# A change to a kernel

A Trainium2 kernel in Tile for eight cores. Each change is traced through the code before it is run; then its result is given, and at the end why.

## The inputs

From the reference program:

~~~python
kernel_name = 'mk_adj_resnorm_d2_adj_256_4a4ca0'
~~~

The reference program's inputs, by name, type and shape, before any split over the cores:

~~~text
x: bfloat16 [64, 256, 256]
adj: bfloat16 [64, 256, 256]
L0_gnn_W: bfloat16 [256, 256]
L0_gnn_b: bfloat16 [256]
L0_gnn_alpha: bfloat16 [1]
L1_gnn_w_se: bfloat16 [3, 256]
L1_gnn_b_se: bfloat16 [3]
L1_gnn_conv1_w: bfloat16 [256, 256, 1]
L1_gnn_bn1_g: bfloat16 [256]
L1_gnn_bn1_b: bfloat16 [256]
L1_gnn_bn1_m: bfloat16 [256]
L1_gnn_bn1_v: bfloat16 [256]
L1_gnn_conv2_w: bfloat16 [256, 256, 17]
L1_gnn_bn2_g: bfloat16 [256]
L1_gnn_bn2_b: bfloat16 [256]
L1_gnn_bn2_m: bfloat16 [256]
L1_gnn_bn2_v: bfloat16 [256]
L1_gnn_w_msg: bfloat16 [256, 256]
L1_gnn_b_msg: bfloat16 [256]
L1_gnn_w_ih: bfloat16 [768, 512]
L1_gnn_b_ih: bfloat16 [768]
L1_gnn_w_hh: bfloat16 [768, 256]
L1_gnn_b_hh: bfloat16 [768]
~~~

## The kernel

This version passes the check below.

~~~python
from concourse import mybir
import concourse.bass as bass
from concourse.libnrt import CoreAddress, get_dma_mask_from_physical, logical_to_physical_core_id
from concourse.masks import make_identity
BF = mybir.dt.bfloat16
F32 = mybir.dt.float32
ALU = mybir.AluOpType
ACT = mybir.ActivationFunctionType
AX = mybir.AxisListType
def input_shard_spec():
    ax = ("core_a", "core_b", "hbm")
    return {"x": (ax, None, None), "adj": (ax, None, None), "L1_gnn_conv2_w": (None, "hbm", None)}
def chip_cores(arm):
    first = arm.logical - arm.logical % 8
    return [logical_to_physical_core_id(first + r, arm.node_id_4, trn_type="TRN2") for r in range(8)]
def kernel(tc, ins, outs):
    nc = tc.nc
    V, S, G, T = nc.vector, nc.scalar, nc.gpsimd, nc.tensor
    out = outs[0]
    NB = 8
    from contextlib import ExitStack
    with ExitStack() as es:
        cp = es.enter_context(tc.tile_pool(name="const", bufs=1))
        bp = es.enter_context(tc.tile_pool(name="big", bufs=1))
        op = es.enter_context(tc.tile_pool(name="over", bufs=1))
        wp = es.enter_context(tc.tile_pool(name="wqp", bufs=1))
        sh = es.enter_context(tc.tile_pool(name="shared", bufs=1))
        wk = es.enter_context(tc.tile_pool(name="work", bufs=2))
        sp = es.enter_context(tc.tile_pool(name="small", bufs=3))
        ps = es.enter_context(tc.tile_pool(name="ps", bufs=4, space=bass.MemoryType.PSUM))
        pc = es.enter_context(tc.tile_pool(name="pc", bufs=2, space=bass.MemoryType.PSUM))
        pst = es.enter_context(tc.tile_pool(name="pst", bufs=2, space=bass.MemoryType.PSUM))
        def pbank(shape):
            return ps.tile(shape, F32, name="pb", tag="pb")
        def cbank(shape):
            return pc.tile(shape, F32, name="pc", tag="pc")
        def pbt(shape):
            return pst.tile(shape, BF, name="pt", tag="pt")
        pid = nc.sync.partition_id()
        x_sb = op.tile([128, 16, 256], BF, name="x_sb", offset=0)
        adj_sb = op.tile([128, 16, 256], BF, name="adj_sb", offset=8192)
        def load_pair(g):
            for eng, dst, src in ((nc.sync, adj_sb, ins["adj"]), (nc.scalar, x_sb, ins["x"])):
                eng.dma_start(
                    out=dst[:, 4 * g : 4 * g + 4, :].rearrange("p (b t) m -> p b (t m)", t=2),
                    in_=src[2 * g : 2 * g + 2].rearrange("b (p t) m -> p b (t m)", t=2),
                )
        load_pair(0)
        W_raw = sh.tile([128, 2, 256], BF, name="W_raw", offset=0)
        w1_raw = sh.tile([128, 2, 256], BF, name="w1_raw", offset=1024)
        wm_raw = sh.tile([128, 2, 256], BF, name="wm_raw", offset=2048)
        whh_raw = sh.tile([128, 6, 256], BF, name="whh_raw", offset=3072)
        wih_raw = sh.tile([128, 6, 512], BF, name="wih_raw", offset=6144)
        w2_raw = sh.tile([128, 2, 128 * 17], BF, name="w2_raw", offset=12288)
        al_b = cp.tile([128, 1], BF, name="al_b")
        nc.sync.dma_start(out=al_b[:], in_=ins["L0_gnn_alpha"][:].partition_broadcast(128))
        nc.sync.dma_start(out=W_raw[:], in_=ins["L0_gnn_W"].rearrange("(c p) f -> p c f", p=128))
        b_bc = cp.tile([128, 256], BF, name="b_bc")
        nc.scalar.dma_start(out=b_bc[:], in_=ins["L0_gnn_b"][:].partition_broadcast(128))
        v2row = cp.tile([4, 128], BF, name="v2row")
        for i, nm in enumerate(("bn2_g", "bn2_v")):
            nc.sync.dma_start(out=v2row[2 * i : 2 * i + 2, :], in_=ins["L1_gnn_" + nm].rearrange("(c p) -> c p", p=128))
        load_pair(1)
        nw = 127 * 17 + 5
        nc.sync.dma_start(
            out=w2_raw[:, :, 0:nw],
            in_=ins["L1_gnn_conv2_w"].rearrange("(c p) f k -> p c (f k)", p=128)[:, :, bass.ds((pid // 2) * 4, nw)],
        )
        load_pair(2)
        nc.sync.dma_start(out=wm_raw[:], in_=ins["L1_gnn_w_msg"].rearrange("(c p) f -> p c f", p=128))
        nc.sync.dma_start(out=w1_raw[:], in_=ins["L1_gnn_conv1_w"].rearrange("(c p) f o -> p c (f o)", p=128))
        ident = cp.tile([128, 128], BF, name="ident")
        make_identity(nc, ident[:])
        ones_r = cp.tile([1, 128], BF, name="ones_r")
        V.memset(ones_r[:], 1.0)
        ones_c = cp.tile([128, 1], BF, name="ones_c")
        V.memset(ones_c[:], 1.0)
        mhalf = cp.tile([128, 4], F32, name="mhalf")
        V.memset(mhalf[:], -0.5)
        vrow = cp.tile([32, 128], BF, name="vrow")
        V.memset(vrow[:], 0.0)
        nc.sync.dma_start(
            out=adj_sb[:, 12:16, :].rearrange("p (b t) m -> p b (t m)", t=2),
            in_=ins["adj"][6:8].rearrange("b (p t) m -> p b (t m)", t=2),
        )
        nc.sync.dma_start(
            out=x_sb[:, 12:16, :].rearrange("p (b t) m -> p b (t m)", t=2),
            in_=ins["x"][6:8].rearrange("b (p t) m -> p b (t m)", t=2),
        )
        vo = {}
        r0 = 0
        for nm, c in (
            ("bn1_g", 2),
            ("bn2_g", 2),
            ("bn1_b", 2),
            ("bn2_b", 2),
            ("bn1_m", 2),
            ("bn2_m", 2),
            ("bn1_v", 2),
            ("bn2_v", 2),
            ("b_ih", 6),
            ("b_hh", 6),
        ):
            nc.sync.dma_start(out=vrow[r0 : r0 + c, :], in_=ins["L1_gnn_" + nm].rearrange("(c p) -> c p", p=128))
            vo[nm] = r0
            r0 += c
        wse_raw = cp.tile([3, 256], BF, name="wse_raw")
        nc.sync.dma_start(out=wse_raw[:], in_=ins["L1_gnn_w_se"][:, :])
        bm_bc = cp.tile([128, 256], BF, name="bm_bc")
        nc.sync.dma_start(out=bm_bc[:], in_=ins["L1_gnn_b_msg"][:].partition_broadcast(128))
        bm_row = cp.tile([1, 259], BF, name="bm_row")
        nc.sync.dma_start(out=bm_row[:, 256:259], in_=ins["L1_gnn_b_se"][:].unsqueeze(0))
        nc.sync.dma_start(out=whh_raw[:], in_=ins["L1_gnn_w_hh"].rearrange("(c p) f -> p c f", p=128))
        nc.sync.dma_start(out=wih_raw[:], in_=ins["L1_gnn_w_ih"].rearrange("(c p) f -> p c f", p=128))
        al = cp.tile([128, 1], F32, name="al")
        V.tensor_scalar(al[:], al_b[:], 1e-10, None, ALU.max)
        adjT = bp.tile([128, NB, 2, 256], BF, name="adjT")
        x1T = bp.tile([128, 2, NB, 256], BF, name="x1T")
        hP = bp.tile([128, 2, 2, NB, 2, 68], BF, name="hP")
        msg = bp.tile([128, 16, 256], BF, name="msg")
        nmpT = op.tile([128, NB, 2, 256], BF, name="nmpT", offset=0)
        cvT = op.tile([128, NB, 2, 256], BF, name="cvT", offset=8192)
        hPz = hP[:].rearrange("p i e b t c -> p (i e b t) c")
        G.memset(hPz[:, :, 0:2], 0.0)
        G.memset(hPz[:, :, 66:68], 0.0)
        FL = [cp.tile([128, 2, 4, 32], BF, name="FL%d" % g) for g in range(2)]
        FR = [cp.tile([128, 2, 4, 32], BF, name="FR%d" % g) for g in range(2)]
        for g in range(2):
            G.memset(FL[g][:], 0.0)
            G.memset(FR[g][:], 0.0)
            G.memset(FL[g][:, :, :, 14:16], 1.0)
            G.memset(FR[g][:, :, :, 12:14], 1.0)
        def wtrans(raw, oc_n, ic_n, nm, eng):
            t = cp.tile([128, ic_n, oc_n * 128], BF, name=nm)
            step = 2 if oc_n == 2 else 1
            for i0 in range(0, ic_n, step):
                p = pbt([128, step, oc_n * 128])
                for i in range(step):
                    ic = i0 + i
                    for oc in range(oc_n):
                        T.transpose(p[:, i, oc * 128 : oc * 128 + 128], raw[:, oc, ic * 128 : ic * 128 + 128], ident[:])
                if eng is S:
                    S.copy(out=t[:, i0 : i0 + step, :], in_=p[:])
                else:
                    V.tensor_copy(out=t[:, i0 : i0 + step, :], in_=p[:])
            return t
        def wturn(raw, ic_n, nm, oc_n=6):
            t = cp.tile([128, ic_n, oc_n * 128], BF, name=nm)
            blocks = [(ic, oc) for ic in range(ic_n) for oc in range(oc_n)]
            tf = t[:].rearrange("p i f -> p (i f)")
            for k in range(0, len(blocks), 4):
                p = cbank([128, 512])
                for j, (ic, oc) in enumerate(blocks[k : k + 4]):
                    T.matmul(
                        p[:, j * 128 : j * 128 + 128],
                        lhsT=raw[:, oc, ic * 128 : ic * 128 + 128],
                        rhs=ident2[:],
                        start=True,
                        stop=True,
                    )
                S.copy(out=tf[:, k * 128 : k * 128 + 512], in_=p[:])
            return t
        s2 = cp.tile([128, 2], F32, name="s2")
        deg = cp.tile([128, 16], F32, name="deg")
        dinv = cp.tile([128, 16], F32, name="dinv")
        sqd = cp.tile([128, 16], F32, name="sqd")
        asq = cp.tile([128, 16], F32, name="asq")
        def col(t, j):
            return t[:, j : j + 1]
        st = {g: {} for g in range(4)}
        def l0_t(g):
            pt = pbt([128, 2, 2, 256])
            for b in range(2):
                for mc in range(2):
                    for c in range(2):
                        src = adj_sb[:, 4 * g + 2 * b + c, :].rearrange("p (m t) -> p t m", t=2)[:, mc]
                        T.transpose(pt[:, b, mc, c * 128 : c * 128 + 128], src, ident[:])
            st[g]["pt"] = pt
        def l0_e(g, eng):
            dst = adjT[:, 2 * g : 2 * g + 2]
            if eng is S:
                S.copy(out=dst, in_=st[g]["pt"][:])
            else:
                V.tensor_copy(out=dst, in_=st[g]["pt"][:])
        def l0_deg(g):
            d0 = cbank([128, 4])
            for j in range(4):
                b, c = divmod(j, 2)
                for mc in range(2):
                    T.matmul(
                        d0[:, j : j + 1],
                        lhsT=adjT[:, 2 * g + b, mc, c * 128 : c * 128 + 128],
                        rhs=ones_c[:],
                        start=mc == 0,
                        stop=mc == 1,
                    )
            st["d0", g] = d0
        def l0_inv(g):
            sl = slice(4 * g, 4 * g + 4)
            d0 = sp.tile([128, 4], F32, name="d0")
            V.tensor_copy(out=d0[:], in_=st["d0", g][:])
            V.scalar_tensor_tensor(deg[:, sl], d0[:], 0.0, d0[:], ALU.is_equal, ALU.add)
            G.tensor_tensor(dinv[:, sl], deg[:, sl], mhalf[:], ALU.pow)
            V.tensor_scalar(asq[:, sl], deg[:, sl], al[:], None, ALU.mult)
        def l0_ds(g):
            sl = slice(4 * g, 4 * g + 4)
            V.tensor_tensor(sqd[:, sl], deg[:, sl], dinv[:, sl], ALU.mult)
            dS = wk.tile([128, 4, 128], BF, name="dS")
            for j in range(4):
                if g < 2:
                    S.activation(dS[:, j, :], ident[:], ACT.Copy, scale=col(sqd, 4 * g + j))
                else:
                    G.tensor_scalar(dS[:, j, :], ident[:], col(sqd, 4 * g + j), None, ALU.mult)
            st[g]["dS"] = dS
        def l0_xs(g):
            for j in range(4 * g, 4 * g + 4):
                V.tensor_scalar(x_sb[:, j, :], x_sb[:, j, :], col(dinv, j), None, ALU.mult)
        def l0_a(g, js=range(4)):
            if js[0] == 0:
                st[g]["aD"] = wk.tile([128, 4, 128], BF, name="aD", bufs=3)
            aD = st[g]["aD"]
            for j in js:
                jj = 4 * g + j
                b, c = divmod(j, 2)
                V.scalar_tensor_tensor(
                    aD[:, j, :],
                    ident[:],
                    col(asq, jj),
                    adjT[:, 2 * g + b, c, c * 128 : c * 128 + 128],
                    ALU.mult,
                    ALU.add,
                )
        def l0_xb(g):
            sl = slice(4 * g, 4 * g + 4)
            xb = wk.tile([128, 4, 256], BF, name="xb")
            (G if g else V).tensor_tensor(xb[:], x_sb[:, sl, :], b_bc[:].unsqueeze(1).broadcast_to((128, 4, 256)), ALU.add)
            st[g]["xb"] = xb
        def l0_b(g, mid=None):
            s = st[g]
            hTs = []
            for b in range(2):
                if b and mid:
                    mid()
                p = pbank([128, 2, 256])
                for fc in range(2):
                    for nb in range(2):
                        for mc in range(2):
                            rhs = (
                                s["aD"][:, 2 * b + mc, :]
                                if mc == nb
                                else adjT[:, 2 * g + b, mc, nb * 128 : nb * 128 + 128]
                            )
                            T.matmul(
                                p[:, fc, nb * 128 : nb * 128 + 128],
                                lhsT=x_sb[:, 4 * g + 2 * b + mc, fc * 128 : fc * 128 + 128],
                                rhs=rhs,
                                start=mc == 0,
                                stop=mc == 1,
                            )
                hT = wk.tile([128, 2, 256], BF, name="hT%d" % b)
                S.copy(out=hT[:], in_=p[:])
                hTs.append(hT)
            s["hTs"] = hTs
        def l0_c(g):
            s = st[g]
            hTs = s["hTs"]
            mv = sp.tile([128, 4, 2], F32, name="mv")
            pys = []
            for b in range(2):
                p = pbank([128, 2, 256])
                for c in range(2):
                    for fc in range(2):
                        T.matmul(
                            p[:, c, :],
                            lhsT=hTs[b][:, fc, c * 128 : c * 128 + 128],
                            rhs=WT[:, fc, :],
                            start=fc == 0,
                            stop=False,
                        )
                    T.matmul(
                        p[:, c, :],
                        lhsT=s["dS"][:, 2 * b + c, :],
                        rhs=s["xb"][:, 2 * b + c, :],
                        start=False,
                        stop=True,
                    )
                for c in range(2):
                    bs = sp.tile([128, 6], F32, name="bs")
                    V.bn_stats(out=bs[:], in_=p[:, c, :])
                    V.bn_aggr(out=mv[:, 2 * b + c, :], in_=bs[:])
                pys.append(p)
            s["mv"], s["pys"] = mv, pys
        def l0_rstd(g):
            s = st[g]
            mv = s["mv"]
            rstd = sp.tile([128, 4], F32, name="rstd")
            V.scalar_tensor_tensor(rstd[:], deg[:, 4 * g : 4 * g + 4], 1e-5, mv[:, :, 1], ALU.mult, ALU.add)
            G.tensor_tensor(rstd[:], rstd[:], mhalf[:], ALU.pow)
            s["rstd"] = rstd
        def l0_x1(g):
            s = st[g]
            mv, pys, rstd = s["mv"], s["pys"], s["rstd"]
            nmr = sp.tile([128, 4], F32, name="nmr")
            V.scalar_tensor_tensor(nmr[:], mv[:, :, 0], -1.0, rstd[:], ALU.mult, ALU.mult)
            x1 = wk.tile([128, 4, 256], BF, name="x1")
            for j in range(4):
                S.activation(
                    x1[:, j, :], pys[j // 2][:, j % 2, :], ACT.Identity, bias=nmr[:, j : j + 1], scale=rstd[:, j : j + 1]
                )
            s["x1"] = x1
        def l0_ln(g):
            l0_rstd(g)
            l0_x1(g)
        def l0_d(g):
            x1 = st[g]["x1"]
            pt = pbt([128, 2, 2, 256])
            for dc in range(2):
                for j in range(4):
                    T.transpose(
                        pt[:, dc, j // 2, (j % 2) * 128 : (j % 2) * 128 + 128], x1[:, j, dc * 128 : dc * 128 + 128], ident[:]
                    )
            V.tensor_copy(out=x1T[:, :, 2 * g : 2 * g + 2, :], in_=pt[:])
        def msgs(g):
            for b in range(2 * g, 2 * g + 2):
                p = pbank([128, 2, 256])
                for c in range(2):
                    for dc in range(2):
                        T.matmul(
                            p[:, c, :],
                            lhsT=x1T[:, dc, b, c * 128 : c * 128 + 128],
                            rhs=wm2[:, dc, :],
                            start=dc == 0,
                            stop=dc == 1,
                        )
                m = wk.tile([128, 2, 256], BF, name="mb")
                V.tensor_tensor(m[:], p[:], bm_bc[:].unsqueeze(1).broadcast_to((128, 2, 256)), ALU.add)
                V.tensor_scalar(msg[:, 2 * b : 2 * b + 2, :], m[:], 0.0, None, ALU.max)
        def conv1(g):
            for oc in range(2):
                p = pbank([128, 4, 64, 2])
                for ic in range(2):
                    T.matmul(
                        p[:],
                        lhsT=w1T[:, ic, oc * 128 : oc * 128 + 128],
                        rhs=x1T[:, ic, 2 * g : 2 * g + 2, :],
                        start=ic == 0,
                        stop=ic == 1,
                    )
                S.activation(
                    hP[:, oc, :, 2 * g : 2 * g + 2, :, 2:66].rearrange("p e b t c -> p (b t) c e"),
                    p[:],
                    ACT.Relu,
                    bias=t1[:, oc : oc + 1],
                    scale=s1[:, oc : oc + 1],
                )
        def adj_s(q4):
            b0 = 4 * q4
            p = pbank([128, 2, 4, 3])
            for q in range(4):
                for c in range(2):
                    for dc in range(2):
                        T.matmul(
                            p[:, c, q, :],
                            lhsT=x1T[:, dc, b0 + q, c * 128 : c * 128 + 128],
                            rhs=wse2[:, dc, :],
                            start=dc == 0,
                            stop=False,
                        )
                    T.matmul(p[:, c, q, :], lhsT=ones_r[:], rhs=bm_row[:, 256:259], start=False, stop=True)
            st["s", q4] = p
        def adj_feat(q4):
            p = st["s", q4]
            L, R = FL[q4], FR[q4]
            s = sp.tile([128, 2, 4, 3], F32, name="s")
            sq = sp.tile([128, 2, 4, 3], F32, name="sq")
            nsq = sp.tile([128, 2, 4, 1], F32, name="nsq")
            V.tensor_copy(out=s[:], in_=p[:])
            V.tensor_copy(out=R[:, :, :, 0:3], in_=s[:])
            V.tensor_tensor(R[:, :, :, 3:6], s[:], R[:, :, :, 0:3], ALU.subtract)
            V.tensor_copy(out=R[:, :, :, 6:12], in_=R[:, :, :, 0:6])
            for i in range(2):
                V.tensor_scalar(L[:, :, :, 3 * i : 3 * i + 3], R[:, :, :, 0:3], 2.0, None, ALU.mult)
                V.tensor_scalar(L[:, :, :, 6 + 3 * i : 9 + 3 * i], R[:, :, :, 3:6], 2.0, None, ALU.mult)
            V.tensor_tensor(sq[:], s[:], s[:], ALU.mult)
            V.tensor_reduce(out=nsq[:], in_=sq[:], axis=AX.X, op=ALU.add, negate=True)
            V.tensor_copy(out=L[:, :, :, 12:13], in_=nsq[:])
            V.tensor_tensor(L[:, :, :, 13:14], nsq[:], L[:, :, :, 12:13], ALU.subtract)
            V.tensor_copy(out=R[:, :, :, 14:16], in_=L[:, :, :, 12:14])
        def adj_tr(q4):
            L, R = FL[q4], FR[q4]
            pt = pbt([128, 2, 2, 128])
            for i, F in enumerate((L, R)):
                for c in range(2):
                    T.transpose(pt[:, i, c, :], F[:, c, :, :].rearrange("p b f -> p (b f)"), ident[:])
            FT = wk.tile([128, 2, 2, 128], BF, name="FT")
            V.tensor_copy(out=FT[:], in_=pt[:])
            st["FT", q4] = FT
        def adj_g(q4, qs):
            FT = st["FT", q4]
            pg = {q: pbank([128, 2, 256]) for q in qs}
            for mc in range(2):
                for q in qs:
                    rs = slice(32 * q, 32 * q + 32)
                    T.matmul(
                        pg[q][:, mc, :],
                        lhsT=FT[rs, 0, mc, :],
                        rhs=FT[rs, 1, :, :],
                        start=True,
                        stop=True,
                        tile_position=(32 * q, 0),
                    )
            for q in qs:
                A = wk.tile([128, 2, 256], BF, name="A")
                S.activation(A[:], pg[q][:], ACT.Exp)
                V.tensor_tensor(A[:], A[:], adjT[:, 4 * q4 + q, :, :], ALU.mult)
                st["A", 4 * q4 + q] = A
        def adj_n(q4, qs):
            for q in qs:
                bb = 4 * q4 + q
                A = st["A", bb]
                p = pbank([128, 2, 256])
                for dc in range(2):
                    for mc in range(2):
                        T.matmul(
                            p[:, dc, :],
                            lhsT=msg[:, 2 * bb + mc, dc * 128 : dc * 128 + 128],
                            rhs=A[:, mc, :],
                            start=mc == 0,
                            stop=mc == 1,
                        )
                S.copy(out=nmpT[:, bb, :, :], in_=p[:])
        wq = wp.tile([128, 8, 10, 256], BF, name="wq", offset=0)
        T0, T1, T2, T3, S02, S13, S01, S23, SA, TX = range(10)
        wst = sh.tile([128, 10, 256], BF, name="wst", offset=21504)
        dg2 = cp.tile([128, 2, 128], BF, name="dg2")
        def bn2_scale():
            pt = pbt([128, 4])
            T.transpose(pt[:], v2row[:], ident[:4, :4])
            v2 = cp.tile([128, 4], F32, name="v2")
            V.tensor_copy(out=v2[:], in_=pt[:])
            V.tensor_scalar(v2[:, 2:4], v2[:, 2:4], 1e-5, None, ALU.add)
            G.tensor_tensor(s2[:], v2[:, 2:4], mhalf[:, 0:2], ALU.pow)
            st["v2"] = v2
        def bn2_diag():
            V.tensor_tensor(s2[:], s2[:], st["v2"][:, 0:2], ALU.mult)
            for c in range(2):
                V.tensor_scalar(dg2[:, c, :], ident[:], s2[:, c : c + 1], None, ALU.mult)
        def conv2_weights():
            for k0, n in ((0, 2), (2, 2), (4, 1)):
                p = cbank([128, n, 256])
                for k in range(n):
                    for oc in range(2):
                        k17 = w2_raw[:, oc, :].rearrange("p (f k) -> p f k", k=17)
                        T.matmul(
                            p[:, k, oc * 128 : oc * 128 + 128],
                            lhsT=k17[:, :, k0 + k],
                            rhs=dg2[:, oc, :],
                            start=True,
                            stop=True,
                        )
                d = k0 if k0 < 4 else TX
                if k0 == 2:
                    V.tensor_copy(out=wst[:, d : d + n, :], in_=p[:])
                else:
                    S.copy(out=wst[:, d : d + n, :], in_=p[:])
        def conv2_sums():
            V.tensor_tensor(wst[:, S02 : S13 + 1, :], wst[:, T0 : T1 + 1, :], wst[:, T2 : T3 + 1, :], ALU.add)
            ph = wst[:, T0 : T3 + 1, :].rearrange("p (a b) f -> p a b f", b=2)
            V.tensor_tensor(wst[:, S01 : S23 + 1, :], ph[:, :, 0, :], ph[:, :, 1, :], ALU.add)
            V.tensor_tensor(wst[:, SA, :], wst[:, S01, :], wst[:, S23, :], ALU.add)
        def taps(base, n5):
            return [(i, base) for i in range(4)] + ([(3, TX)] if n5 else [])
        def conv2(q4):
            b0 = 4 * q4
            def P(i, sh_=0, n=68):
                return hP[:, :, i // 2, b0 : b0 + 4, i % 2, sh_ : sh_ + n]
            def lt(nm, n):
                return wk.tile([128, 2, 4, 68], BF, name=nm, tag=nm, bufs=1)
            def sub(nm, a, b, n):
                t = lt(nm, n)
                V.tensor_tensor(t[:, :, :, 0:n], a, b, ALU.subtract)
                return t
            L22 = hP[:, :, 1, b0 : b0 + 4, 1, :]
            E1 = sub("E1", P(2), P(3), 68)
            F1 = sub("F1", P(0, 1, 67), P(3, 0, 67), 67)
            L21 = sub("L21", P(1), P(3), 68)
            L23 = sub("L23", P(1, 1, 67), P(3, 0, 67), 67)
            E0 = sub("E0", P(0), P(1), 68)
            F0 = sub("F0", P(2), P(1), 68)
            L11 = sub("L11", E0[:], E1[:], 68)
            L13 = sub("L13", E0[:, :, :, 1:68], E1[:, :, :, 0:67], 67)
            L31 = sub("L31", F0[:, :, :, 0:67], F1[:, :, :, 0:67], 67)
            L33 = sub("L33", F0[:, :, :, 1:68], F1[:, :, :, 0:67], 67)
            def leaf(p, src, tp, oc, stop=True):
                n = 2 * len(tp)
                i = 0
                for ic in range(2):
                    for t, w in enumerate(tp):
                        T.matmul(
                            p,
                            lhsT=wq[:, 2 * w[0] + ic, w[1], oc * 128 : oc * 128 + 128],
                            rhs=src[:, ic, :, t : t + 64],
                            start=i == 0,
                            stop=stop and i == n - 1,
                        )
                        i += 1
            for oc in range(2):
                pa = cbank([128, 4, 64])
                leaf(pa[:], L22, taps(SA, True), oc)
                m22 = wk.tile([128, 256], BF, name="m22")
                S.copy(out=m22[:], in_=pa[:].rearrange("p b c -> p (b c)"))
                pe = cbank([128, 2, 4, 64])
                leaf(pe[:, 0], E1, taps(S02, True), oc)
                leaf(pe[:, 1], F1, taps(S13, False), oc)
                ex = wk.tile([128, 2, 256], BF, name="ex")
                S.copy(out=ex[:], in_=pe[:].rearrange("p k b c -> p k (b c)"))
                pf = cbank([128, 2, 4, 64])
                leaf(pf[:, 0], L21, taps(S01, True), oc)
                leaf(pf[:, 1], L23, taps(S23, False), oc)
                e2 = wk.tile([128, 2, 256], BF, name="e2")
                S.copy(out=e2[:], in_=pf[:].rearrange("p k b c -> p k (b c)"))
                pq = wk.tile([128, 2, 256], BF, name="pq")
                V.tensor_tensor(pq[:], ex[:], m22[:].unsqueeze(1).broadcast_to((128, 2, 256)), ALU.add)
                rr = wk.tile([128, 2, 2, 256], BF, name="rr")
                for e in range(2):
                    V.tensor_tensor(
                        rr[:, e], pq[:], e2[:, e : e + 1, :].broadcast_to((128, 2, 256)), ALU.add
                    )
                    V.tensor_tensor(
                        rr[:, e].rearrange("p k (b c) -> p k b c", b=4),
                        rr[:, e].rearrange("p k (b c) -> p k b c", b=4),
                        x1T[:, oc, b0 : b0 + 4, :].rearrange("p b (k c e) -> p e k b c", e=2, k=2)[:, e],
                        ALU.add,
                    )
                for e in range(2):
                    po = cbank([128, 2, 4, 64])
                    for k in range(2):
                        src, base, n5 = (((L11, T0, True), (L31, T1, False)), ((L13, T2, False), (L33, T3, False)))[e][k]
                        tp = taps(base, n5)
                        leaf(po[:, k], src, tp, oc)
                    u = wk.tile([128, 2, 256], BF, name="u")
                    V.tensor_tensor(u[:], po[:].rearrange("p k b c -> p k (b c)"), rr[:, e], ALU.add)
                    S.activation(
                        cvT[:, b0 : b0 + 4, oc, :].rearrange("p b (k c e) -> p e k b c", e=2, k=2)[:, e],
                        u[:].rearrange("p k (b c) -> p k b c", b=4),
                        ACT.Relu,
                        bias=t2[:, oc : oc + 1],
                    )
        def gru(b0, nb, half=None):
            bs = slice(b0, b0 + nb)
            nt = 256 if half is None else 128
            tk = slice(0, 256) if half is None else slice(128 * half, 128 * half + 128)
            src_i = [cvT[:, bs, 0, tk], cvT[:, bs, 1, tk], nmpT[:, bs, 0, tk], nmpT[:, bs, 1, tk]]
            src_h = [x1T[:, 0, bs, tk], x1T[:, 1, bs, tk]]
            def gt(nm):
                return wk.tile([128, nb, nt], BF, name="%s%d" % (nm, b0), tag=nm, padded_shape=[128, 2, 256])
            yT = wk.tile([128, 2, nb, nt], BF, name="yT%d" % b0, tag="yT", padded_shape=[128, 2, 2, 256])
            for dc in range(2):
                def gate(gi, use_i, use_h, bank, stop=True):
                    p = bank([128, nb, nt])
                    o = gi * 256 + dc * 128
                    ops = []
                    if use_h:
                        ops += [(whhT[:, i, o : o + 128], src_h[i]) for i in range(2)]
                    if use_i:
                        ops += [(wihT[:, i, o : o + 128], src_i[i]) for i in (2, 3, 0, 1)]
                    for j, (l, r) in enumerate(ops):
                        T.matmul(p[:], lhsT=l, rhs=r, start=j == 0, stop=stop and j == len(ops) - 1)
                    return p
                pr = gate(0, True, True, pbank)
                r = gt("r")
                S.activation(r[:], pr[:], ACT.Sigmoid, bias=brz[:, dc : dc + 1])
                ph = gate(2, False, True, pbank)
                t = gt("t")
                V.scalar_tensor_tensor(t[:], ph[:], bhn[:, dc : dc + 1], r[:], ALU.add, ALU.mult)
                pn = gate(2, True, False, cbank, stop=half is None)
                pz = gate(1, True, True, pbank)
                z = gt("z")
                S.activation(z[:], pz[:], ACT.Sigmoid, bias=brz[:, 2 + dc : 3 + dc])
                w = gt("f")
                if b0 < 4:
                    S.activation(w[:], pz[:], ACT.Sigmoid, bias=nbrz[:, 2 + dc : 3 + dc], scale=-1.0)
                else:
                    V.tensor_scalar(w[:], z[:], -1.0, 1.0, ALU.mult, ALU.add)
                n = gt("n")
                if half is None:
                    V.tensor_tensor(t[:], pn[:], t[:], ALU.add)
                    S.activation(n[:], t[:], ACT.Tanh, bias=bin_[:, dc : dc + 1])
                else:
                    T.matmul(pn[:], lhsT=ident[:], rhs=t[:], start=False, stop=True)
                    S.activation(n[:], pn[:], ACT.Tanh, bias=bin_[:, dc : dc + 1])
                u = gt("d")
                V.tensor_scalar(u[:], z[:], 1.0, None, ALU.add)
                V.tensor_tensor(u[:], u[:], x1T[:, dc, bs, tk], ALU.mult)
                V.tensor_tensor(w[:], w[:], n[:], ALU.mult)
                V.tensor_tensor(yT[:, dc, :, :], u[:], w[:], ALU.add)
            return yT
        ov = out.rearrange("(r b) (p t) f -> b p r (t f)", r=8, t=2)
        def finish(cc, recv, every, b0, nb, yT, p2p=False, half=None):
            nj = 2 * nb if half is None else 1
            if p2p:
                j0 = half or 0
                ob = every[:, 0, j0 : j0 + nj, :]
            else:
                ob = wk.tile([128, nj, 256], BF, name="ob%d" % b0, tag="ob", padded_shape=[128, 4, 256])[:]
            pt = pst.tile([128, nj, 256], BF, name="pt", tag="pt", padded_shape=[128, 4, 256])
            mv = sp.tile([128, 4, 2], F32, name="mv2")
            for j in range(nj):
                for dc in range(2):
                    T.transpose(
                        pt[:, j, dc * 128 : dc * 128 + 128],
                        yT[:, dc, j // 2, (j % 2) * 128 : (j % 2) * 128 + 128],
                        ident[:],
                    )
            for j in range(nj):
                bs = sp.tile([128, 6], F32, name="bs2")
                V.bn_stats(out=bs[:], in_=pt[:, j, :])
                V.bn_aggr(out=mv[:, j, :], in_=bs[:])
            rstd = sp.tile([128, 4], F32, name="rstd2")
            V.tensor_scalar(rstd[:, 0:nj], mv[:, 0:nj, 1], 1e-5, None, ALU.add)
            G.tensor_tensor(rstd[:, 0:nj], rstd[:, 0:nj], mhalf[:, 0:nj], ALU.pow)
            if b0 < 6:
                nmr = sp.tile([128, 4], F32, name="nmr2")
                V.scalar_tensor_tensor(nmr[:, 0:nj], mv[:, 0:nj, 0], -1.0, rstd[:, 0:nj], ALU.mult, ALU.mult)
            for j in range(nj):
                if b0 < 6:
                    S.activation(ob[:, j, :], pt[:, j, :], ACT.Identity, bias=nmr[:, j : j + 1], scale=rstd[:, j : j + 1])
                else:
                    V.tensor_scalar(
                        ob[:, j, :], pt[:, j, :], mv[:, j, 0:1], rstd[:, j : j + 1], ALU.subtract, ALU.mult
                    )
            ev = (every[:] if half is None else every[:, :, half : half + 1, :]).rearrange("p r c f -> p r (c f)")
            obf = ob.rearrange("p c f -> p (c f)")
            if not p2p:
                inc = cc.remote_dma_broadcast_einops(ev, obf, remote_sem=recv, repeat="R p f -> S p R f")
                cc.wait_inc(recv, inc, acquire=[ev])
            else:
                for arm in tc.SwitchCoreId([mybir.EngineType.Pool]):
                    phys = chip_cores(arm)
                    masks = [get_dma_mask_from_physical(c, phys[0]) for c in phys]
                    me = arm.logical % 8
                    to = CoreAddress.from_physical(phys[0])
                    if me:
                        cc.remote_dma(
                            ev[:, me, :],
                            obf,
                            remote_sem=recv,
                            pid=to.pnc,
                            routing_id=to.rid,
                            dma_engine_mask=masks[me],
                        )
                    else:
                        if b0 == 4:
                            cc.wait_entry_barrier(synchronizes=[ev])
                        cc.wait_inc(recv, sum(bin(m).count("1") for m in masks[1:]), acquire=[ev])
            def store():
                if half is not None:
                    nc.sync.dma_start(out=ov[b0][:, :, half * 256 : half * 256 + 256], in_=every[:, :, half, :])
                    return
                for b in range(nb):
                    nc.sync.dma_start(
                        out=ov[b0 + b], in_=every[:, :, 2 * b : 2 * b + 2, :].rearrange("p r t f -> p r (t f)")
                    )
            if p2p:
                with tc.If(pid == 0):
                    store()
            else:
                store()
        wflat = wq[:].rearrange("p r t f -> p r (t f)")
        with tc.collective(replica_groups=[list(range(8))], shared_outs=[wflat], sems=1) as cc:
            with tc.manual_schedule(
                engines={
                    mybir.EngineType.PE,
                    mybir.EngineType.Activation,
                    mybir.EngineType.DVE,
                    mybir.EngineType.Pool,
                }
            ):
                l0_t(0)
                l0_e(0, V)
                l0_deg(0)
                l0_xb(0)
                l0_inv(0)
                l0_a(0)
                WT = wtrans(W_raw, 2, 2, "WT", S)
                l0_xs(0)
                l0_ds(0)
                l0_t(1)
                l0_e(1, V)
                l0_b(0, lambda: l0_deg(1))
                l0_xb(1)
                l0_inv(1)
                l0_a(1)
                bn2_scale()
                l0_xs(1)
                l0_ds(1)
                l0_xb(2)
                l0_c(0)
                l0_t(2)
                l0_e(2, S)
                l0_b(1)
                l0_deg(2)
                l0_rstd(0)
                bn2_diag()
                l0_inv(2)
                l0_a(2, (0, 1))
                conv2_weights()
                l0_x1(0)
                l0_a(2, (2, 3))
                l0_xs(2)
                l0_ds(2)
                l0_c(1)
                l0_rstd(1)
                l0_d(0)
                ident2 = cp.tile([128, 128], BF, name="ident2")
                V.tensor_copy(out=ident2[:], in_=ident[:])
                l0_b(2)
                conv2_sums()
                inc = cc.remote_dma_broadcast_einops(
                    wflat, wst[:].rearrange("p t f -> p (t f)"), remote_sem=cc.sems[0], repeat="R p f -> S p R f"
                )
                pt = pbt([128, 40])
                T.transpose(pt[:, 0:32], vrow[:], ident[:32, :32])
                for ic in range(2):
                    T.transpose(pt[:, 32 + 4 * ic : 35 + 4 * ic], wse_raw[:, ic * 128 : ic * 128 + 128], ident[:3, :3])
                cv = cp.tile([128, 40], F32, name="cv")
                for lo, hi in ((0, 32), (32, 35), (36, 39)):
                    V.tensor_copy(out=cv[:, lo:hi], in_=pt[:, lo:hi])
                s12 = cp.tile([128, 4], F32, name="s12")
                t12 = cp.tile([128, 4], F32, name="t12")
                V.tensor_scalar(s12[:], cv[:, vo["bn1_v"] : vo["bn1_v"] + 4], 1e-5, None, ALU.add)
                G.tensor_tensor(s12[:], s12[:], mhalf[:], ALU.pow)
                wm2 = wturn(wm_raw, 2, "wm2", 2)
                w1T = wturn(w1_raw, 2, "w1T", 2)
                l0_x1(1)
                V.tensor_tensor(s12[:], s12[:], cv[:, vo["bn1_g"] : vo["bn1_g"] + 4], ALU.mult)
                V.tensor_tensor(t12[:], s12[:], cv[:, vo["bn1_m"] : vo["bn1_m"] + 4], ALU.mult)
                V.tensor_tensor(t12[:], cv[:, vo["bn1_b"] : vo["bn1_b"] + 4], t12[:], ALU.subtract)
                s1, t1, t2 = s12[:, 0:2], t12[:, 0:2], t12[:, 2:4]
                brz = cp.tile([128, 4], F32, name="brz")
                V.tensor_tensor(brz[:], cv[:, vo["b_ih"] : vo["b_ih"] + 4], cv[:, vo["b_hh"] : vo["b_hh"] + 4], ALU.add)
                nbrz = cp.tile([128, 4], F32, name="nbrz")
                V.tensor_scalar(nbrz[:], brz[:], -1.0, None, ALU.mult)
                bin_ = cv[:, vo["b_ih"] + 4 : vo["b_ih"] + 6]
                bhn = cv[:, vo["b_hh"] + 4 : vo["b_hh"] + 6]
                wse2 = cp.tile([128, 2, 3], BF, name="wse2")
                V.tensor_copy(
                    out=wse2[:], in_=cv[:, 32:40].rearrange("p (i f) -> p i f", i=2)[:, :, 0:3]
                )
                l0_t(3)
                l0_e(3, S)
                l0_xb(3)
                conv1(0)
                l0_d(1)
                l0_c(2)
                l0_deg(3)
                l0_rstd(2)
                l0_inv(3)
                l0_a(3)
                l0_x1(2)
                l0_xs(3)
                l0_ds(3)
                l0_b(3)
                msgs(0)
                conv1(1)
                l0_d(2)
                l0_c(3)
                l0_rstd(3)
                msgs(1)
                l0_x1(3)
            cc.wait_inc(cc.sems[0], inc, acquire=[wflat])
        adj_s(0)
        adj_feat(0)
        msgs(2)
        adj_tr(0)
        conv1(2)
        l0_d(3)
        adj_g(0, (0, 1))
        adj_s(1)
        adj_feat(1)
        adj_n(0, (0, 1))
        msgs(3)
        adj_g(0, (2, 3))
        conv1(3)
        adj_n(0, (2, 3))
        adj_tr(1)
        for qs in ((0, 1), (2, 3)):
            adj_g(1, qs)
            adj_n(1, qs)
        whhT = wturn(whh_raw, 2, "whhT")
        wihT = wturn(wih_raw, 4, "wihT")
        ev = [sh.tile([128, 8, 4, 256], BF, name="every%d" % i, offset=16384 * i) for i in range(2)]
        evs = [e[:].rearrange("p r c f -> p r (c f)") for e in ev]
        with tc.collective(replica_groups=[list(range(8))], shared_outs=evs, sems=2) as cc:
            conv2(0)
            finish(cc, cc.sems[0], ev[0], 0, 2, gru(0, 2))
            finish(cc, cc.sems[1], ev[1], 2, 2, gru(2, 2))
        conv2(1)
        ev = [wp.tile([128, 8, 2, 256], BF, name="every%d" % (4 + i), offset=8192 * i) for i in range(4)]
        evs = [e[:].rearrange("p r c f -> p r (c f)") for e in ev]
        with tc.collective(replica_groups=[list(range(8))], shared_outs=evs, sems=5) as cc:
            parts = [(4, None), (5, None), (6, None), (7, 0), (7, 1)]
            ys = [gru(4, 1)]
            for i, (b, half) in enumerate(parts):
                if i + 1 < len(parts):
                    ys.append(gru(parts[i + 1][0], 1, parts[i + 1][1]))
                with tc.high_priority():
                    finish(cc, cc.sems[i], ev[b - 4], b, 1, ys[i], True, half)
~~~

## The check

Each version is built for the chip and then run in the instruction-level simulator with its race detector on. The run must end, and the outputs must be finite and agree with the reference within bounds. A version can fail by a data race, a semaphore race, a deadlock, NaN or inf, wrong values, a read of memory that it has not written, or a refusal by the build. The simulator fills memory that was never written with NaN and refuses most reads of bytes that still belong to an earlier tile. Tile gives a tile its slot at its first write; tiles of one tag take their slots in the order in which the code first writes them, while other ready work may be reordered; a deadlock over slots is found when the kernel is built. The race detector takes semaphore waits and drains, with what follows from them, as order. Queue order serves between TensorE's matmuls and transposes, except in the row-tile case below; on another engine it does not order a compute instruction's write after an earlier compute instruction's read, whatever the distance. It also counts as data races, when nothing orders them, two engines on one PSUM bank and 32-partition quadrant, reads included; two matmuls from different row tiles of one tiling mode into one bank and quadrant; and two Pool instructions in which different Q7 cores both read or both write the same 16 partitions, the cores being counted from each operand's start partition. A wait on an engine's compute instruction covers its earlier compute instructions. Most reads of SBUF or PSUM bytes last written under another tensor's name are refused, padding included.

## Change 1, to the kernel above

~~~diff
--- before.py
+++ after.py
@@ -182,8 +182,8 @@
                 S.copy(out=dst, in_=st[g]["pt"][:])
             else:
                 V.tensor_copy(out=dst, in_=st[g]["pt"][:])
-        def l0_deg(g):
-            d0 = cbank([128, 4])
+        def l0_deg(g, bank=cbank):
+            d0 = bank([128, 4])
             for j in range(4):
                 b, c = divmod(j, 2)
                 for mc in range(2):
@@ -207,7 +207,7 @@
             V.tensor_tensor(sqd[:, sl], deg[:, sl], dinv[:, sl], ALU.mult)
             dS = wk.tile([128, 4, 128], BF, name="dS")
             for j in range(4):
-                if g < 2:
+                if g < 3:
                     S.activation(dS[:, j, :], ident[:], ACT.Copy, scale=col(sqd, 4 * g + j))
                 else:
                     G.tensor_scalar(dS[:, j, :], ident[:], col(sqd, 4 * g + j), None, ALU.mult)
@@ -261,13 +261,13 @@
                 S.copy(out=hT[:], in_=p[:])
                 hTs.append(hT)
             s["hTs"] = hTs
-        def l0_c(g):
+        def l0_c(g, bank=pbank):
             s = st[g]
             hTs = s["hTs"]
             mv = sp.tile([128, 4, 2], F32, name="mv")
             pys = []
             for b in range(2):
-                p = pbank([128, 2, 256])
+                p = bank([128, 2, 256])
                 for c in range(2):
                     for fc in range(2):
                         T.matmul(
@@ -464,10 +464,10 @@
                 else:
                     S.copy(out=wst[:, d : d + n, :], in_=p[:])
         def conv2_sums():
-            V.tensor_tensor(wst[:, S02 : S13 + 1, :], wst[:, T0 : T1 + 1, :], wst[:, T2 : T3 + 1, :], ALU.add)
+            G.tensor_tensor(wst[:, S02 : S13 + 1, :], wst[:, T0 : T1 + 1, :], wst[:, T2 : T3 + 1, :], ALU.add)
             ph = wst[:, T0 : T3 + 1, :].rearrange("p (a b) f -> p a b f", b=2)
-            V.tensor_tensor(wst[:, S01 : S23 + 1, :], ph[:, :, 0, :], ph[:, :, 1, :], ALU.add)
-            V.tensor_tensor(wst[:, SA, :], wst[:, S01, :], wst[:, S23, :], ALU.add)
+            G.tensor_tensor(wst[:, S01 : S23 + 1, :], ph[:, :, 0, :], ph[:, :, 1, :], ALU.add)
+            G.tensor_tensor(wst[:, SA, :], wst[:, S01, :], wst[:, S23, :], ALU.add)
         def taps(base, n5):
             return [(i, base) for i in range(4)] + ([(3, TX)] if n5 else [])
         def conv2(q4):
@@ -705,20 +705,20 @@
                 l0_inv(2)
                 l0_a(2, (0, 1))
                 conv2_weights()
+                conv2_sums()
                 l0_x1(0)
                 l0_a(2, (2, 3))
                 l0_xs(2)
                 l0_ds(2)
                 l0_c(1)
+                inc = cc.remote_dma_broadcast_einops(
+                    wflat, wst[:].rearrange("p t f -> p (t f)"), remote_sem=cc.sems[0], repeat="R p f -> S p R f"
+                )
                 l0_rstd(1)
                 l0_d(0)
                 ident2 = cp.tile([128, 128], BF, name="ident2")
                 V.tensor_copy(out=ident2[:], in_=ident[:])
                 l0_b(2)
-                conv2_sums()
-                inc = cc.remote_dma_broadcast_einops(
-                    wflat, wst[:].rearrange("p t f -> p (t f)"), remote_sem=cc.sems[0], repeat="R p f -> S p R f"
-                )
                 pt = pbt([128, 40])
                 T.transpose(pt[:, 0:32], vrow[:], ident[:32, :32])
                 for ic in range(2):
@@ -730,9 +730,9 @@
                 t12 = cp.tile([128, 4], F32, name="t12")
                 V.tensor_scalar(s12[:], cv[:, vo["bn1_v"] : vo["bn1_v"] + 4], 1e-5, None, ALU.add)
                 G.tensor_tensor(s12[:], s12[:], mhalf[:], ALU.pow)
-                wm2 = wturn(wm_raw, 2, "wm2", 2)
                 w1T = wturn(w1_raw, 2, "w1T", 2)
                 l0_x1(1)
+                l0_c(2, cbank)
                 V.tensor_tensor(s12[:], s12[:], cv[:, vo["bn1_g"] : vo["bn1_g"] + 4], ALU.mult)
                 V.tensor_tensor(t12[:], s12[:], cv[:, vo["bn1_m"] : vo["bn1_m"] + 4], ALU.mult)
                 V.tensor_tensor(t12[:], cv[:, vo["bn1_b"] : vo["bn1_b"] + 4], t12[:], ALU.subtract)
@@ -747,23 +747,23 @@
                 V.tensor_copy(
                     out=wse2[:], in_=cv[:, 32:40].rearrange("p (i f) -> p i f", i=2)[:, :, 0:3]
                 )
+                l0_rstd(2)
                 l0_t(3)
                 l0_e(3, S)
                 l0_xb(3)
                 conv1(0)
                 l0_d(1)
-                l0_c(2)
-                l0_deg(3)
-                l0_rstd(2)
+                l0_deg(3, pbank)
                 l0_inv(3)
+                l0_x1(2)
+                conv1(1)
+                wm2 = wturn(wm_raw, 2, "wm2", 2)
                 l0_a(3)
-                l0_x1(2)
                 l0_xs(3)
                 l0_ds(3)
                 l0_b(3)
+                l0_d(2)
                 msgs(0)
-                conv1(1)
-                l0_d(2)
                 l0_c(3)
                 l0_rstd(3)
                 msgs(1)
~~~

### Trace

1. The diff, hunk by hunk:
- `l0_deg(g, bank=cbank)`: the PSUM tag of `d0` becomes a parameter ("pc" or "pb").
- `if g < 3` in `l0_ds`: dS(2) is written by ACT in place of Pool.
- `l0_c(g, bank=pbank)`: the tag of the two `pys` banks becomes a parameter.
- `conv2_sums`: three adds on `wst` go from DVE to Pool.
- `conv2_sums()` moves to just after `conv2_weights()`, and the broadcast of `wst` into `wflat` to just after `l0_c(1)`.
- `wm2` moves later; `l0_c(2, cbank)` moves to after `l0_x1(1)`.
- `l0_rstd(2)` moves before `l0_t(3)`; `l0_deg(3, pbank)`, `l0_x1(2)`, `conv1(1)`, `wm2`, `l0_d(2)` and `msgs(0)` are reordered.

2. Operand legality. `S.activation(dS[:, j, :], ident[:], ACT.Copy, scale=col(sqd, ...))` reads SBUF and a [128,1] F32 column and writes bf16 SBUF; g=0 and g=1 use the same form. The Pool adds have operands in `wst`, which comes from `sh`, an SBUF pool, so the Trainium skill's ban on GpSimd touching PSUM does not bite. Shapes: 2x256 for rows 4..5 from rows 0..1 and 2..3; `ph[:, :, 0, :]` is rows 0,2 and `ph[:, :, 1, :]` rows 1,3, into rows 6..7; row 8 from rows 6 and 7. The bf16 add on Pool has the form of `xb`. Values are unchanged.

3. Are the inputs of the sums written first? `conv2_weights` writes rows 0..1 by ACT, 2..3 by DVE and 9 by ACT, all before `conv2_sums()`. The sums fill 4..8. The broadcast comes later and reads all ten rows. Every byte is written under `wst`.

4. Does the third Pool add race with the second? It reads rows 6 and 7 that the second wrote. The Trainium skill's GPSIMD page warns that successive Pool instructions are no barrier between Q7 cores. All operands start at partition 0 and span 128, so each core reads only what it wrote, and the read-after-write is a tracked dependency for which a semaphore is generated. The same tracking covers the broadcast's read of `wst` after Pool's write. No conflicting core mapping exists.

5. Can the earlier broadcast hold Pool in a cycle? Pool in order: pow of inv(2), three sums, broadcast, pow of rstd(1). The sums need `cbank` copies by ACT and DVE. The ACT copies stand before `l0_x1(0)`; the DVE copy stands after `l0_a(2, (0, 1))`, which needs asq and adjT(2). `bn2_diag` needs the s2 pow, earlier on Pool. `l0_x1(0)` needs the rstd(0) pow, also earlier. If the broadcast waits for peers, each peer reaches its own point without this core's later Pool work; the only wait for received data, `cc.wait_inc(cc.sems[0], inc, ...)`, is still at the end. `inc` is bound before it. The destination `wq` has no earlier user in `wp`. No cycle.

6. "pc" tag, two slots. Sequence: d0(0), d0(1), d0(2), three of conv2_weights, one of w1T, two of `l0_c(2)`, one of wm2. d0(2) is freed by `V.tensor_copy` in inv(2) before the weights; the third weights bank needs the first one's `S.copy` or the second one's `V.tensor_copy`, and neither needs the third bank. w1T (four blocks, one bank) is copied by ACT before `l0_x1(1)`. c(2) takes both slots and keeps them until `l0_x1(2)`. Does anything between them want "pc"? `l0_t(3)` and `l0_d(1)` use "pt", `conv1(0)` uses "pb", and `l0_deg(3, pbank)` was given "pb" for this purpose. `wm2` stands after `l0_x1(2)`. In that window ACT runs e(3), conv1(0), x1(2), none waiting for wm2. The tag closes.

7. "pb" tag, four slots. b(0): 2, freed by the hT copies. c(0): 2, held to x1(0). b(1): 2, freed at once. c(1): 2, after `l0_x1(0)` in the text. b(2): the other pair while c(1) is held. x1(1) frees c(1). Then conv1(0) takes 2, deg(3) 1, conv1(1) 2, b(3) 2, msgs(0) 2, each evacuated by ACT or DVE right after its matmuls. c(3) holds 2 across msgs(1), which takes 2 others. The fifth tile, deg(3) plus conv1(1), needs only conv1(0)'s activations, which come earlier on ACT. The odd rotation changes no hold. `d0` of [128,4] F32 fits the bank.

8. "pt" tag, two slots: d(0), the 40-column tile, t(3), d(1), d(2), each evacuated before the next but one. Correct.

9. SBUF rotation. dS(2) takes the slot of dS(0), read by c(0), earlier in the text; dS(3) takes that of dS(1), read by c(1). hT of b(3) replaces that of b(1), also read by c(1); hT of b(2) is now read by c(2) before b(3). xb(3) replaces xb(1), read by c(1). x1(2) replaces x1(0), read by d(0); x1(3) replaces x1(1), read by d(1); d(2) reads x1(2) before x1(3) is written. mv and rstd have three slots, and g=3 replaces g=0. xb(2) is written before c(0) although it needs the slot of xb(0); c(0) needs no Pool work after xb(2), so it is freed. No stale overwrite.

10. Moved reads. conv1(0) needs w1T, s1, t1 and x1T batches 0,1 from d(0): all earlier. conv1(1) needs batches 2,3 from d(1): earlier. msgs(0) needs wm2: bound and written before. `ident2` is copied before w1T. l0_a(3) comes after inv(3), which computes asq(3); xb(3) still reads raw `x_sb` before `l0_xs(3)` scales it. l0_rstd(2) follows c(2), which fills mv. l0_b(3) follows xs(3) and a(3).

11. PSUM sharing in c(2): could DVE, ACT and PE meet in one bank? All matmuls of a batch precede its `bn_stats`, each tile is one 2 KiB bank, and `l0_x1(2)` reads through nmr and rstd, which depend on mv. The c=1 group's start clears bits only after the c=0 group is finished, so no partial sum is lost. wm2 reuses a bank after ACT's reads, a tracked release. Clean.

12. Weighing. No tile grows and none is added, and no semaphore count changes. The riskiest new access is c(2) holding both "pc" banks until x1(2); `l0_deg(3, pbank)` and the place of `wm2 = wturn(...)` after `l0_x1(2)` close it. The second risk is the Pool-written source of the broadcast, closed by the tracked dependency. The forecast is that the check passes.

Verdict before the run: it passes the check (chance of passing: 90 in 100).

### Result

The version passed the check.

## Why change 1 passed

A near version deadlocked:

~~~text
concourse.bass_interp.DeadlockException: Deadlock detected!
Tile pc_618 (needed by I-619, InstMatmult from kernel.py::190) is waiting for a slot of tag 'pc' (without tag= or offset=, a tile's tag is its name) of pool 'pc' (bufs=2); all of that tag's slots are held by pc_550, pc_563.
Tile every0_1078 (needed by I-1080, InstRemoteDMABroadcastHostgenTriggerAnt from kernel.py::794) is waiting for a slot of tag 'offset=0 bytes=16384 bufs=1 align_bytes=32' of pool 'shared' (bufs=1); live tiles on the bytes of that tag's free slots: whh_raw_133, wih_raw_134, wm_raw_132.
If the tiles on a line above must be live at the same time, raise bufs= for their tag or give some of them another tag.
[cut]
~~~

From that version to this one:

~~~diff
--- before.py
+++ after.py
@@ -183,6 +183,6 @@
             else:
                 V.tensor_copy(out=dst, in_=st[g]["pt"][:])
-        def l0_deg(g):
-            d0 = cbank([128, 4])
+        def l0_deg(g, bank=cbank):
+            d0 = bank([128, 4])
             for j in range(4):
                 b, c = divmod(j, 2)
@@ -754,5 +754,5 @@
                 conv1(0)
                 l0_d(1)
-                l0_deg(3)
+                l0_deg(3, pbank)
                 l0_inv(3)
                 l0_x1(2)
~~~

The riskiest spot is `l0_c(2, cbank)`. Tag `pc` has two slots (`bufs=2`). The call fills both, and they stay held until `l0_x1(2)` reads `pys`. Any `pc` tile first written in between must wait for that read.

`l0_deg(3)` stands in that window. In the near version it took `cbank`. The message says pc_618, needed by the matmul I-619, waits for a slot of tag `pc` while pc_550 and pc_563 hold both. Line 190 is the matmul of `l0_deg`, and only the call for g=3 differs in the version that passed: pc_618 is d0 of g=3, and the holders are the two `l0_c(2, cbank)` tiles.

The wait closes on itself. Under `tc.manual_schedule`, DVE keeps the written order, and `l0_inv(3)` copies d0 before the `nmr` of `l0_x1(2)`. The activations that free the slots need `nmr`, `nmr` stands behind that copy, and the copy needs I-619.

`l0_deg(3, pbank)` takes a slot of the four-slot tag `pb`. There the earlier holders, the `l0_c(1)`, `l0_b(2)` and `conv1(0)` tiles, are freed by ACT reads written before `l0_x1(2)`. The next `pc` user, `wm2 = wturn(wm_raw, 2, "wm2", 2)`, comes after `l0_x1(2)`. The deciding rule comes from the message and the code: a slot's release must not depend on the tile waiting for it, unless another slot of the tag can come free for that tile before that release.

The `every0_1078` line is likely a consequence: the raw weights it lists cannot be released once the build stalls.

On a chip. No chip run of this version is shown, and a pass in the simulator leaves that open.

The trace in hindsight. The forecast was right. Step 6 decided it: it found both `pc` slots held until `l0_x1(2)`, asked what else wants the tag there, and closed on `l0_deg(3, pbank)` and on the place of `wm2`. It did not spell out that `nmr` stands behind `l0_inv(3)` on DVE, which is what makes the near version's wait a cycle.

No step's conclusion is false, but step 5 calls `cc.wait_inc` a wait: it only declares the count that will arrive and holds no engine, and the later accesses of `wq` do the waiting.

Step 5's "If the broadcast waits for peers" rested on builder behaviour that is not printed. The pass settles the doubts of steps 4 and 5, the Pool sums feeding the broadcast and its earlier place, for the simulator only.

To carry over. When a tile that is held for long moves to another PSUM tag, list every tile of that tag first written before its release, and follow the release back through each engine's fixed order. If that path needs one of those tiles and no slot of the tag can come free for it before that release, the build deadlocks.
